# A change to a kernel

A Trainium2 kernel in raw Bass. Each change is traced through the code before it is run; then its result is given, and at the end why.

## The kernel

This version passes the check below. Parts that the changes do not touch are left out, as marked.

~~~python
from contextlib import ExitStack
import concourse.bass as bass
from concourse import mybir
F32 = mybir.dt.float32
BF16 = mybir.dt.bfloat16
I32 = mybir.dt.int32
U32 = mybir.dt.uint32
ALU = mybir.AluOpType
ACT = mybir.ActivationFunctionType
AX_X = mybir.AxisListType.X
P = 128
# ... lines 12 to 19 stand in the diff
    NX = a["L0_ffn_gate_w"].shape[1]
    NB = -(-N // P)
    NPAD = NB * P
    LAST = N - (NB - 1) * P
    KD = D // P
    UE = TPU * P
    NU = -(-E // UE)
    GROUPS = -(-NU // RING)
    NUP = GROUPS * RING
    UC = -(-(NUP + 1) // P)
    NCOL = UC * P * TPU
    ND = a["L1_gnn_weight"].shape[0]
# ... lines 32 to 35 left out
    with ctx:
        def sb(name, shape, dt=F32):
            return ctx.enter_context(nc.sbuf_tensor(name, shape, dt))
        def sem(name):
            return ctx.enter_context(nc.semaphore(name))
# ... lines 41 to 49 left out
        t3_rows = t3_d.rearrange("(n r) d -> n (r d)", r=ND)
        ident = sb("ident", [P, P])
# ... lines 52 to 57 left out
        dis = sb("dis", [P, NB])
        src_idx = sb("src_idx", [P, NCOL], I32)
        rel_idx = sb("rel_idx", [P, NCOL], I32)
        dst_t = sb("dst_t", [P, NCOL])
        w_t = sb("w_t", [P, NCOL])
        w_gcn = sb("w_gcn", [P, 3, KD, D])
        b_gcn = sb("b_gcn", [P, 3, D])
        gate = sb("gate", [P, 2, KD, NX])
        gate_b = sb("gate_b", [P, NX])
        w_rel = sb("w_rel", [P, KD, ND, D])
# ... lines 68 to 72 left out
        b2_sb = sb("b2_sb", [NX, 2, D])
        def moe_views(t, kf, f):
            n1, n2 = NX * KD * f, NX * kf * D
# ... lines 76 to 85 left out
        x_in = sb("x_in", [P, 2, D])
        s_sum = sb("s_sum", [P, D])
        s_tr = sb("s_tr", [P, KD, P])
        t_a = sb("t_a", [P, D])
        t_b = sb("t_b", [P, D])
# ... lines 91 to 96 stand in the diff
        acc = sb("acc", [P, D])
        hid = sb("hid", [P, 2, F0])
        gel = hid
# ... lines 100 to 108 stand in the diff
        exs = sb("exs", [P, 4])
        pr = sb("pr", [P, NX])
# ... lines 111 to 114 left out
        cw = sb("cw", [P, NX])
        cw_tr = sb("cw_tr", [NX, P])
        raw = [moe0[:, n * UC * UE:(n + 1) * UC * UE].rearrange("p (c j) -> p c j", c=UC) for n in range(9)]
        x_all = moe0[:, 0:NB * D].rearrange("p (b d) -> p b d", b=NB)
        ps = [ctx.enter_context(nc.psum_tensor(f"ps{n}", [P, 512], F32)) for n in range(8)]
# ... lines 120 to 140 left out
        src_t = early([P, NCOL])
# ... lines 142 to 152 left out
        before = sb("before", [P, 64, UC])
        cnt = sb("cnt", [P, 64])
        row = sb("row", [1, 8, 64])
        s_fill, s_load, s_const, s_cf, s_raw = sem("fill"), sem("edges_in"), sem("consts"), sem("floats"), sem("w_in")
        s_etr, s_cnt, s_cps, s_oh, s_deg, s_taken = (sem("edge_tr"), sem("counts"), sem("count_sums"),
                                                    sem("deg_onehot"), sem("deg_sum"), sem("tables_taken"))
# ... lines 159 to 164 stand in the diff
            def _(sp):
                sp.wait_ge(s_fill, 1)
                n = 0
                for name, dst, shift in (("dst", dst_r, 0), ("dst", dstn_r, 1), ("src", src_r, 0),
                                         ("edge_type_8", typ_r, 0), ("edge_weight", w_r, 0)):
                    flat = a[name]
                    sp.dma_start(dst[:, 0:UC - 1, :], flat[shift * UE:shift * UE + FULL].rearrange(
                        "(c p j) -> p c j", p=P, j=UE)).then_inc(s_load, 16)
                    at = shift * UE + FULL
# ... lines 174 to 182 left out
                sp.sem_inc(s_raw, 1)
# ... lines 184 to 201 left out
            def _(act):
                for m, w in enumerate(("L0_gnn_Wp", "L0_gnn_W1", "L0_gnn_W2")):
                    act.dma_start(w_gcn[:, m, :, :], a[w].rearrange("(k p) n -> p k n", p=P)).then_inc(s_misc, 16)
                for m, w in enumerate(("L0_gnn_bp", "L0_gnn_b1", "L0_gnn_b2")):
                    act.dma_start(b_gcn[:, m, :], a[w].partition_broadcast(P)).then_inc(s_misc, 16)
                act.dma_start(gate[:, 0, :, :], a["L0_ffn_gate_w"].rearrange("(k p) e -> p k e", p=P)).then_inc(s_misc, 16)
# ... lines 208 to 212 left out
                act.dma_start(b2_sb[:, 0, :], a["L0_ffn_b2"]).then_inc(s_misc, 16)
                act.dma_start(b2_sb[:, 1, :], a["L1_ffn_b2"]).then_inc(s_misc, 16)
                for r in range(ND):
                    act.dma_start(w_rel[:, :, r, :], a["L1_gnn_weight"][r].rearrange("(k p) n -> p k n", p=P)).then_inc(s_misc, 16)
                act.wait_ge(s_dv, 1)
                act.activation(deg_s[:, 0, :], deg[:, :], ACT.Sqrt).then_inc(s_ds, 1)
                act.wait_ge(s_misc, 16 * (3 + 3 + 1 + KD * NX + 1 + 2 + ND))
            @block.vector
            def _(dve):
# ... lines 222 to 234 left out
                dve.tensor_tensor(before[:, :, :], tmin[:, None, :].broadcast_to([P, 64, UC]),
                                  cnt[:, :, None].broadcast_to([P, 64, UC]), ALU.is_lt)
                dve.drain()
# ... lines 238 to 254 stand in the diff
                dve.tensor_scalar(hilo_i[:, :], dst_i[:, :], P - 1, None, ALU.bitwise_and)
                dve.drain()
                dve.tensor_copy(lo_b[:, :], hilo_i[:, :])
                dve.drain()
                dve.tensor_scalar(hilo_i[:, :], dst_i[:, :], P.bit_length() - 1, None, ALU.arith_shift_right)
# ... lines 260 to 264 left out
                A, C, NN, FL, T, T2 = 0, 1, 2, 3, 4, 5
# ... lines 266 to 320 left out
            def _(pe):
                pe.wait_ge(s_const, 1)
                pe.wait_ge(s_cf, 1)
# ... lines 324 to 330 stand in the diff
                pe.matmul(ps[0][0:1, 0:64], ones[:, :], cnt[:, :], start=True, stop=True).then_inc(s_cps, 1)
                with pe.Fori(0, NUP * TPU // 16) as g:
# ... lines 333 to 345 left out
        s_xz, s_x, s_xs, s_ve, s_sd = sem("x_padded"), sem("x_in"), sem("x_saved"), sem("var_all"), sem("std_all")
        s_ln, s_lt, s_lc, s_h, s_ho = sem("ln"), sem("ln_tr"), sem("ln_tr_sb"), sem("h0"), sem("h0_sb")
        s_hd = [sem(f"h0_saved{n}") for n in range(2)]
# ... lines 349 to 353 left out
        with nc.Block() as block:
            @block.sync
            def _(sp):
# ... lines 357 to 361 left out
                def save(b, par, g):
                    sp.wait_ge(s_ho, b + 1)
                    sp.dma_start(h0_d[bass.ds(b * P, P), :], h_out[:, par, :]).then_inc(s_hd[par], 16)
                    sp.dma_start(t1_d[bass.ds(b * P, P), :], t_out[:, par, :]).then_inc(s_hd[par], 16)
# ... lines 366 to 374 left out
            def _(act):
                act.wait_ge(s_ve, 1)
                act.activation(rstd_all[:, 1, :], rstd_all[:, 0, :], ACT.Sqrt).then_inc(s_sd, 1)
                def copy(b, par, g):
                    act.wait_ge(s_lt, b + 1)
                    act.copy(ln_tr[:, par, :, :].rearrange("p k n -> p (k n)"), ps[par][:, 0:D]).then_inc(s_lc, 1)
# ... lines 381 to 440 left out
        def flat(t):
            return t.rearrange("p a b -> p (a b)")
        def sweep(lag, body):
            def at(i):
# ... lines 445 to 453 left out
        slot_sems = [sem(f"ring_slot{k}") for k in range(SLOTS)]
        class Sums:
            def __init__(self, name, before):
                self.before = before
                self.free = sem(f"{name}_units_free")
                self.slot = slot_sems
                self.idx = sem(f"{name}_indices")
                self.idx_free = sem(f"{name}_indices_free")
                self.landed = sem(f"{name}_tiles_landed")
                self.oh = sem(f"{name}_onehot")
                self.mm = sem(f"{name}_products")
            def gather(self, pool, table, cols):
                pool.sem_inc(self.free, RING)
                groups = pool.value_load(params[0:1, 3, 0:1], min_val=GROUPS, max_val=GROUPS * NB + 1)
                pool.sem_inc(self.idx_free, 2)
                half = RING // 2
                with pool.Fori(0, groups) as i:
                    for h in range(2):
# ... lines 472 to 474 left out
                        pool.tensor_copy(idx_now[:, h * n:(h + 1) * n],
                                         cols[:, bass.ds((i % GROUPS) * SLOTS + h * n, n)]).then_inc(self.idx, 1)
                        pool.wait_ge(self.idx, i * 2 + (h + 1))
                        pool.nop(nofuse=True)
                        for u in range(h * half, (h + 1) * half):
                            pool.wait_ge(self.free, i * RING + (u + 1))
                            pool.nop(nofuse=True)
                            for k in range(u * TPU, (u + 1) * TPU):
                                pool.indirect_dma_start(ring[:, k, :], None, table,
                                                        bass.IndirectOffsetOnAxis(idx_now[:, k:k + 1], 0)).then_inc(self.slot[k], 16)
            def land(self, sp):
                groups = sp.value_load(params[0:1, 3, 0:1], min_val=GROUPS, max_val=GROUPS * NB + 1)
                with sp.Fori(0, groups) as i:
                    for k in range(SLOTS):
                        sp.wait_ge(self.slot[k], (i + groups * self.before + 1) * 16)
                        sp.sem_inc(self.landed, 1)
                        if (k + 1) % (SLOTS // 2) == 0:
                            sp.sem_inc(self.idx_free, 1)
            def load(self, eng, b, with_column=False):
                first = eng.value_load(params[0:1, 0, bass.ds(b, 1)], min_val=0, max_val=NUP * NB)
                count = eng.value_load(params[0:1, 1, bass.ds(b, 1)], min_val=1, max_val=NUP + 1)
# ... lines 496 to 504 left out
            def onehots(self, dve, b, weights):
                first, count, column = self.load(dve, b, True)
                dve.tensor_scalar(ids[:, :], iota[:, :], block_off[:, bass.ds(b, 1)], None, ALU.add)
                dve.drain()
# ... lines 509 to 581 stand in the diff
                dve.drain()
        class Load:
            def __init__(self, name, src, dst):
                self.src, self.dst, self.s = src, dst, sem(f"{name}_loaded")
            def issue(self, act, b):
                if not isinstance(b, int) or b > 0:
                    act.wait_ge(self.s, b * 16)
# ... lines 589 to 595 stand in the diff
            @block.sync
# ... lines 597 to 604 left out
            def _(pool):
                sums1.gather(pool, t1_d, src_idx[:, :])
            @block.scalar
            def _(act):
# ... lines 609 to 615 stand in the diff
                    if live(-1):
                        load_h0.issue(act, i + 1)
                sweep(1, body)(act)
                act.wait_ge(s_h1d, 32 * NB)
            @block.tensor
# ... lines 621 to 669 stand in the diff
                else:
                    dve.tensor_copy(lg[:, :], ps[2][:, D:D + NX])
                dve.drain()
                dve.tensor_reduce(nmx[:, 1:2], lg[:, :], AX_X, ALU.max)
# ... lines 674 to 679 stand in the diff
                dve.tensor_scalar(pr[:, :], ex[:, :], exs[:, 1:2], None, ALU.mult)
                dve.drain()
                dve.max(top[:, :], pr[:, :])
                dve.drain()
                dve.max_index(topi[:, :], top[:, :], pr[:, :])
                dve.drain()
                dve.tensor_copy(topf[:, :], topi[:, :])
                if self.which == 1:
                    dve.tensor_tensor(exs[:, 2:3], top[:, 0:1], top[:, 1:2], ALU.add)
                    dve.drain()
                    dve.tensor_scalar(exs[:, 3:4], exs[:, 2:3], 1e-12, None, ALU.max)
                    dve.drain()
                    dve.reciprocal(exs[:, 2:3], exs[:, 3:4])
                dve.drain()
                for n in range(2):
                    dve.tensor_scalar(cws[:, n, :], iota8[:, :], topf[:, n:n + 1], top[:, n:n + 1], ALU.is_equal, ALU.mult)
                dve.drain()
                if self.which == 1:
                    dve.tensor_tensor(pr[:, :], cws[:, 0, :], cws[:, 1, :], ALU.add)
                    dve.drain()
                    dve.tensor_scalar(cw[:, :], pr[:, :], exs[:, 2:3], None, ALU.mult)
# ... lines 701 to 707 stand in the diff
                        pe.wait_ge(self.hid, b * NX + (e - 1))
                    for k in range(KD):
                        m = pe.matmul(ps[3 + e % 2][:, 0:f], l_tr[:, k, :], self.w1[:, k, e, :], start=(k == 0), stop=(k == KD - 1))
                    m.then_inc(self.H, 1)
                def T(e):
                    pe.wait_ge(self.gel, b * NX + (e + 1))
                    for c in range(self.kf):
                        m = pe.transpose(ps[5][:, c * P:(c + 1) * P], gel[:, e % 2, c * P:(c + 1) * P], ident[:, :])
                    m.then_inc(self.T, 1)
                def Y(e):
                    pe.wait_ge(self.hT, b * NX + (e + 1))
                    if e >= 2:
                        pe.wait_ge(self.acc, b * NX + (e - 1))
# ... lines 721 to 756 stand in the diff
                    if e >= 2:
                        dve.wait_ge(self.gel, b * NX + (e - 1))
                    dve.tensor_tensor(hid[:, e % 2, 0:f], ps[3 + e % 2][:, 0:f], self.b1[:, e, :], ALU.add).then_inc(self.hid, 1)
                def acc_(e):
                    dve.wait_ge(self.Y, b * NX + (e + 1))
# ... lines 762 to 783 stand in the diff
                sums2.land(sp)
            @block.gpsimd
            def _(pool):
                sums2.gather(pool, t2_d, src_idx[:, :])
            @block.scalar
            def _(act):
# ... lines 790 to 816 stand in the diff
                act.wait_ge(s_x2d, 16 * NB)
# ... lines 818 to 884 stand in the diff
                for e in range(NX):
# ... lines 886 to 891 left out
            def _(pool):
                sums3.gather(pool, t3_d, rel_idx[:, :])
            @block.scalar
# ... lines 895 to 908 stand in the diff
                            act.dma_start(out[bass.ds((i - 1) * P, P), :], acc[:, :]).then_inc(s_yd, 16)
                sweep(1, body)(act)
                act.wait_ge(s_yd, 16 * NB)
            @block.tensor
            def _(pe):
# ... lines 914 to 952 stand in the diff
        "L0_ffn_gate_w", "L0_ffn_gate_b", "L0_ffn_W1", "L0_ffn_b1", "L0_ffn_W2", "L0_ffn_b2",
# ... lines 954 to 969 left out
~~~

## The check

Each version is built for the chip and then run in the instruction-level simulator with its race detector on. The run must end, and the outputs must be finite and agree with the reference within bounds. A version can fail by a data race, a semaphore race, a deadlock, NaN or inf, wrong values, a read of memory that it has not written, or a refusal by the build. The simulator fills memory that was never written with NaN and refuses most reads of bytes that still belong to an earlier tile. The race detector takes semaphore waits and drains, with what follows from them, as order. Queue order serves between TensorE's matmuls and transposes, except in the row-tile case below; on another engine it does not order a compute instruction's write after an earlier compute instruction's read, whatever the distance. It also counts as data races, when nothing orders them, two engines on one PSUM bank and 32-partition quadrant, reads included; two matmuls from different row tiles of one tiling mode into one bank and quadrant; and two Pool instructions in which different Q7 cores both read or both write the same 16 partitions, the cores being counted from each operand's start partition. A wait on an engine's compute instruction covers its earlier compute instructions. Most reads of SBUF or PSUM bytes last written under another tensor's name are refused, padding included.

## Change 1, to the kernel above

~~~diff
--- before.py
+++ after.py
@@ -12,8 +12,8 @@
 EPS = 1e-5
 NEG_SLOPE = 0.1
 SENTINEL = 8191
-RING = 8
-TPU = 2
+RING = 4
+TPU = 4
 def gnn_ffn_kernel(nc, a, out):
     N, D = a["x"].shape
     E = a["src"].shape[0]
@@ -91,6 +91,7 @@
         x_mid = sb("x_mid", [P, 2, D])
         l_mid = sb("l_mid", [P, D])
         l_tr = sb("l_tr", [P, KD, P])
+        l_tr_next = sb("l_tr_next", [P, KD, P])
         l2 = sb("l2", [P, D])
         l2_tr = sb("l2_tr", [P, KD, P])
         rel_out = sb("rel_out", [P, ND, D])
@@ -100,9 +101,10 @@
         hid_tr = sb("hid_tr", [P, 2, KF0, P])
         stat = sb("stat", [P, 6])
         mv = sb("mv", [P, 2])
-        ve = sb("ve", [P, 1])
-        sd = sb("sd", [P, 1])
-        rs = sb("rs", [P, 4])
+        ve = sb("ve", [P, 2])
+        half_bits = sb("half_bits", [P, 1], I32)
+        rs = sb("rs", [P, 8])
+        warm = sb("warm", [P, 1])
         lg = sb("lg", [P, NX])
         nmx = sb("nmx", [P, 2])
         ex = sb("ex", [P, NX])
@@ -159,6 +161,8 @@
         s_dv, s_ds, s_misc = sem("deg_ready"), sem("deg_root"), sem("weights_in")
         FULL = (UC - 1) * P * UE
         rest_rows = (E - FULL) // UE
+        JB = 4 // UC
+        assert JB * UC == 4 and JB * 2 == TPU
         rest = E - FULL - rest_rows * UE
         with nc.Block() as block:
             @block.sync
@@ -238,17 +242,21 @@
                 dve.tensor_tensor(before[:, 63, :], tmax[:, :], nmin[:, :], ALU.is_gt)
                 dve.drain()
                 dve.tensor_reduce(cnt[:, :], before[:, :, :], AX_X, ALU.add).then_inc(s_cnt, 1)
+                def turned(table, n):
+                    return ps[2 * table + n][:, :].rearrange("p (j u) -> p j u", j=JB)
                 def by_tile(t):
                     return t[:, :].rearrange("p (u j) -> p j u", j=TPU)
                 dve.wait_ge(s_etr, 4)
-                for j in range(TPU):
-                    dve.tensor_copy(by_tile(dst_t)[:, j, :], ps[j][:, :])
-                    dve.tensor_copy(by_tile(src_idx)[:, j, :], ps[2 + j][:, :])
-                    dve.tensor_copy(by_tile(w_t)[:, j, :], ps[6 + j][:, :])
-                    dve.tensor_scalar(by_tile(src_t)[:, j, :], ps[2 + j][:, :], float(ND), None, ALU.mult)
-                dve.drain()
-                for j in range(TPU):
-                    dve.tensor_tensor(by_tile(rel_idx)[:, j, :], by_tile(src_t)[:, j, :], ps[4 + j][:, :], ALU.add)
+                for n in range(2):
+                    js = slice(n * JB, (n + 1) * JB)
+                    dve.tensor_copy(by_tile(dst_t)[:, js, :], turned(0, n))
+                    dve.tensor_copy(by_tile(src_idx)[:, js, :], turned(1, n))
+                    dve.tensor_copy(by_tile(w_t)[:, js, :], turned(3, n))
+                    dve.tensor_scalar(by_tile(src_t)[:, js, :], turned(1, n), float(ND), None, ALU.mult)
+                dve.drain()
+                for n in range(2):
+                    js = slice(n * JB, (n + 1) * JB)
+                    dve.tensor_tensor(by_tile(rel_idx)[:, js, :], by_tile(src_t)[:, js, :], turned(2, n), ALU.add)
                 dve.drain().then_inc(s_taken, 1)
                 dve.tensor_copy(dst_i[:, :], dst_t[:, :])
                 dve.drain()
@@ -324,7 +332,8 @@
                 for n, t in enumerate((dst_f, src_f, typ_f, w_r)):
                     for j in range(TPU):
                         for c in range(UC):
-                            m = pe.transpose(ps[2 * n + j][:, c * P:(c + 1) * P], t[:, c, j * P:(j + 1) * P], ident[:, :])
+                            at = (j % JB) * UC + c
+                            m = pe.transpose(ps[2 * n + j // JB][:, at * P:(at + 1) * P], t[:, c, j * P:(j + 1) * P], ident[:, :])
                     m.then_inc(s_etr, 1)
                 pe.wait_ge(s_cnt, 1)
                 pe.wait_ge(s_taken, 1)
@@ -509,73 +518,69 @@
                 def unit(k, is_first):
                     unit_at = nc.s_assert_within(column + k, 0, NUP, skip_runtime_bounds_check_because="a block's units end at NUP")
                     for j in range(TPU):
-                        dve.wait_ge(self.mm, (first + b + k) * 2 + (j + 1))
-                        if j == 1 and not is_first:
+                        dve.wait_ge(self.mm, (first + b + k) * TPU + (j + 1))
+                        if j == TPU - 1 and not is_first:
                             dve.sem_inc(self.free, 1)
-                        col = bass.ds(unit_at * 2 + j, 1)
+                        col = bass.ds(unit_at * TPU + j, 1)
                         if weights:
                             m = dve.tensor_scalar(onehot[:, j, :], ids[:, :], dst_t[:, col], w_t[:, col], ALU.is_equal, ALU.mult)
                         else:
                             m = dve.tensor_scalar(onehot[:, j, :], ids[:, :], dst_t[:, col], None, ALU.is_equal)
                         m.then_inc(self.oh, 1)
                 self.each(dve, count, unit)
-                dve.wait_ge(self.mm, (first + b + count) * 2 + 2)
+                dve.wait_ge(self.mm, (first + b + count) * TPU + TPU)
             def products(self, pe, b):
                 first, count = self.load(pe, b)
                 def unit(k, is_first):
                     for j in range(TPU):
-                        pe.wait_ge(self.landed, (first + k) * 2 + (j + 1))
-                        pe.wait_ge(self.oh, (first + b + k) * 2 + (j + 1))
+                        pe.wait_ge(self.landed, (first + k) * TPU + (j + 1))
+                        pe.wait_ge(self.oh, (first + b + k) * TPU + (j + 1))
                         at = ((first + k) % RING) * TPU + j
                         pe.matmul(ps[0][:, 0:D], onehot[:, j, :], ring[:, bass.ds(at, 1), :].rearrange("p a d -> p (a d)"),
                                   start=(is_first and j == 0), stop=True, skip_group_check=True).then_inc(self.mm, 1)
                 self.each(pe, count, unit)
-        class Norm:
-            def __init__(self, name):
-                self.ve, self.sd = sem(f"{name}_var"), sem(f"{name}_std")
-            def on_dve(self, dve, b, src, dst):
-                dve.bn_stats(stat[:, :], src)
-                dve.drain()
-                dve.bn_aggr(mv[:, :], stat[:, :])
-                dve.drain()
-                dve.tensor_scalar(ve[:, :], mv[:, 1:2], EPS, None, ALU.add)
-                dve.drain().then_inc(self.ve, 1)
-                dve.wait_ge(self.sd, b + 1)
-                dve.reciprocal(rs[:, 0:1], sd[:, :])
-                dve.drain()
-                dve.scalar_tensor_tensor(out=rs[:, 1:2], in0=rs[:, 0:1], scalar=rs[:, 0:1], in1=ve[:, :], op0=ALU.mult, op1=ALU.mult)
-                dve.drain()
-                dve.tensor_scalar(rs[:, 2:3], rs[:, 1:2], -0.5, 1.5, ALU.mult, ALU.add)
-                dve.drain()
-                dve.tensor_tensor(rs[:, 3:4], rs[:, 2:3], rs[:, 0:1], ALU.mult)
-                dve.drain()
-                return dve.tensor_scalar(dst, src, mv[:, 0:1], rs[:, 3:4], ALU.subtract, ALU.mult)
-            def on_act(self, act, b):
-                act.wait_ge(self.ve, b + 1)
-                act.activation(sd[:, :], ve[:, :], ACT.Sqrt).then_inc(self.sd, 1)
+        def layer_norm(dve, src, dst):
+            dve.bn_stats(stat[:, :], src)
+            dve.drain()
+            dve.bn_aggr(mv[:, :], stat[:, :])
+            dve.drain()
+            dve.tensor_scalar(ve[:, 0:1], mv[:, 1:2], EPS, None, ALU.add)
+            dve.drain()
+            dve.tensor_scalar(ve[:, 1:2], ve[:, 0:1], -0.5, None, ALU.mult)
+            dve.tensor_scalar(half_bits[:, :], ve[:, 0:1].bitcast(I32), 1, None, ALU.arith_shift_right)
+            dve.drain()
+            dve.tensor_scalar(rs[:, 0:1].bitcast(I32), half_bits[:, :], -1.0, float(0x5f3759df), ALU.mult, ALU.add)
+            dve.drain()
+            for n in range(3):
+                dve.scalar_tensor_tensor(out=rs[:, 1:2], in0=rs[:, 0:1], scalar=rs[:, 0:1], in1=ve[:, 1:2], op0=ALU.mult, op1=ALU.mult)
+                dve.drain()
+                dve.scalar_tensor_tensor(out=rs[:, 0:1], in0=rs[:, 1:2], scalar=1.5, in1=rs[:, 0:1], op0=ALU.add, op1=ALU.mult)
+                dve.drain()
+            return dve.tensor_scalar(dst, src, mv[:, 0:1], rs[:, 0:1], ALU.subtract, ALU.mult)
         class Conv:
-            def __init__(self, name, m):
-                self.m = m
+            def __init__(self, name, m, bank):
+                self.m, self.bank = m, bank
                 self.sum, self.tr, self.trc, self.out = (sem(f"{name}_sum"), sem(f"{name}_sum_tr"),
                                                          sem(f"{name}_sum_tr_sb"), sem(f"{name}_conv"))
             def sum_dve(self, dve, b):
                 dve.scalar_tensor_tensor(out=s_sum[:, :], in0=flat(h_in[:, bass.ds(b % 2, 1), :]), scalar=dis[:, bass.ds(b, 1)],
                                          in1=ps[0][:, 0:D], op0=ALU.mult, op1=ALU.add).then_inc(self.sum, 1)
-            def on_pe(self, pe, b):
+            def turn_pe(self, pe, b):
                 pe.wait_ge(self.sum, b + 1)
                 for k in range(KD):
                     m = pe.transpose(ps[1][:, k * P:(k + 1) * P], s_sum[:, k * P:(k + 1) * P], ident[:, :])
                 m.then_inc(self.tr, 1)
+            def turned_act(self, act, b):
+                act.wait_ge(self.tr, b + 1)
+                act.copy(flat(s_tr[:, :, :]), ps[1][:, 0:D]).then_inc(self.trc, 1)
+            def product_pe(self, pe, b):
                 pe.wait_ge(self.trc, b + 1)
                 for k in range(KD):
-                    m = pe.matmul(ps[2][:, 0:D], s_tr[:, k, :], w_gcn[:, self.m, k, :], start=(k == 0), stop=(k == KD - 1))
+                    m = pe.matmul(ps[self.bank][:, 0:D], s_tr[:, k, :], w_gcn[:, self.m, k, :], start=(k == 0), stop=(k == KD - 1))
                 m.then_inc(self.out, 1)
-            def on_act(self, act, b):
-                act.wait_ge(self.tr, b + 1)
-                act.copy(flat(s_tr[:, :, :]), ps[1][:, 0:D]).then_inc(self.trc, 1)
             def out_dve(self, dve, b):
                 dve.wait_ge(self.out, b + 1)
-                dve.scalar_tensor_tensor(out=t_a[:, :], in0=ps[2][:, 0:D], scalar=dis[:, bass.ds(b, 1)],
+                dve.scalar_tensor_tensor(out=t_a[:, :], in0=ps[self.bank][:, 0:D], scalar=dis[:, bass.ds(b, 1)],
                                          in1=flat(h_in[:, bass.ds(b % 2, 1), :]), op0=ALU.mult, op1=ALU.add)
                 dve.drain()
                 dve.tensor_tensor(t_b[:, :], t_a[:, :], b_gcn[:, self.m, :], ALU.add)
@@ -589,7 +594,7 @@
                 act.dma_start(flat(self.dst[:, bass.ds(b % 2, 1), :]), self.src[bass.ds(b * P, P), :]).then_inc(self.s, 16)
             def wait(self, eng, b):
                 eng.wait_ge(self.s, b * 16 + 16)
-        sums1, conv1 = Sums("g1", 0), Conv("g1", 1)
+        sums1, conv1 = Sums("g1", 0), Conv("g1", 1, 2)
         load_h0 = Load("h0", h0_d, h_in)
         s_h1, s_h1d, s_moe0, s_moe1 = sem("h1"), sem("h1_saved"), sem("moe0_in"), sem("moe1_in")
         with nc.Block() as block:
@@ -609,7 +614,7 @@
                 load_h0.issue(act, 0)
                 def body(i, live):
                     if live(1):
-                        conv1.on_act(act, i - 1)
+                        conv1.turned_act(act, i - 1)
                         act.wait_ge(s_h1, i)
                         act.dma_start(h1_d[bass.ds((i - 1) * P, P), :], h_out[:, 0, :]).then_inc(s_h1d, 16)
                         act.dma_start(t2_d[bass.ds((i - 1) * P, P), :], t_out[:, 0, :]).then_inc(s_h1d, 16)
@@ -621,49 +626,51 @@
             def _(pe):
                 def body(i, live):
                     if live(1):
-                        conv1.on_pe(pe, i - 1)
+                        conv1.turn_pe(pe, i - 1)
                     if live(0):
                         sums1.products(pe, i)
+                    if live(1):
+                        conv1.product_pe(pe, i - 1)
                 sweep(1, body)(pe)
             @block.vector
             def _(dve):
-                dve.sem_inc(sums1.mm, 2)
+                dve.sem_inc(sums1.mm, TPU)
                 def body(i, live):
+                    if live(0):
+                        sums1.onehots(dve, i, False)
+                        load_h0.wait(dve, i)
+                        conv1.sum_dve(dve, i)
                     if live(1):
                         dve.wait_ge(s_h1d, (i - 1) * 32)
                         conv1.out_dve(dve, i - 1)
                         dve.tensor_copy(h_out[:, 0, :], t_b[:, :])
                         dve.tensor_scalar(t_out[:, 0, :], t_b[:, :], dis[:, bass.ds(i - 1, 1)], None, ALU.mult)
                         dve.drain().then_inc(s_h1, 1)
-                    if live(0):
-                        sums1.onehots(dve, i, False)
-                        load_h0.wait(dve, i)
-                        conv1.sum_dve(dve, i)
                 sweep(1, body)(dve)
         class Moe:
             def __init__(self, name, which, f, w1, w2, b1):
                 self.which, self.f, self.kf, self.w1, self.w2, self.b1 = which, f, f // P, w1, w2, b1
-                self.lt, self.ltc = sem(f"{name}_tokens_tr"), sem(f"{name}_tokens_tr_sb")
+                self.tok, self.lt, self.ltc, self.ltr = (sem(f"{name}_tokens"), sem(f"{name}_tokens_tr"),
+                                                         sem(f"{name}_tokens_tr_sb"), sem(f"{name}_tokens_for_experts"))
                 self.lg, self.lgs, self.ex = sem(f"{name}_logits"), sem(f"{name}_logits_sb"), sem(f"{name}_exps")
                 self.cw, self.cwt, self.cwtc = sem(f"{name}_weights"), sem(f"{name}_weights_tr"), sem(f"{name}_weights_tr_sb")
                 self.b2 = sem(f"{name}_biases2")
                 self.H, self.hid, self.gel, self.T = sem(f"{name}_H"), sem(f"{name}_hid"), sem(f"{name}_gelu"), sem(f"{name}_T")
                 self.hT, self.Y, self.acc = sem(f"{name}_T_sb"), sem(f"{name}_Y"), sem(f"{name}_acc")
-            def router_pe(self, pe, b):
+            def turn_pe(self, pe, b):
+                pe.wait_ge(self.tok, b + 1)
                 for k in range(KD):
                     m = pe.transpose(ps[1][:, k * P:(k + 1) * P], l_mid[:, k * P:(k + 1) * P], ident[:, :])
                 m.then_inc(self.lt, 1)
+            def turned_act(self, act, b):
+                act.wait_ge(self.lt, b + 1)
+                act.copy(flat(l_tr_next[:, :, :]), ps[1][:, 0:D]).then_inc(self.ltc, 1)
+            def logits_pe(self, pe, b):
                 pe.wait_ge(self.ltc, b + 1)
                 for k in range(KD):
-                    m = pe.matmul(ps[2][:, D:D + NX], l_tr[:, k, :], gate[:, self.which, k, :], start=(k == 0), stop=(k == KD - 1))
+                    m = pe.matmul(ps[2][:, D:D + NX], l_tr_next[:, k, :], gate[:, self.which, k, :], start=(k == 0), stop=(k == KD - 1))
                 m.then_inc(self.lg, 1)
-            def router_act(self, act, b):
-                act.wait_ge(self.lt, b + 1)
-                act.copy(flat(l_tr[:, :, :]), ps[1][:, 0:D]).then_inc(self.ltc, 1)
-                act.wait_ge(self.lgs, b + 1)
-                act.activation(ex[:, :], lg[:, :], ACT.Exp, bias=nmx[:, 0:1], accum_out=exs[:, 0:1])
-                act.drain().then_inc(self.ex, 1)
-            def router_dve(self, dve, b):
+            def logits_dve(self, dve, b):
                 dve.wait_ge(self.lg, b + 1)
                 if self.which == 0:
                     dve.tensor_tensor(lg[:, :], ps[2][:, D:D + NX], gate_b[:, :], ALU.add)
@@ -674,6 +681,17 @@
                 dve.drain()
                 dve.tensor_scalar(nmx[:, 0:1], nmx[:, 1:2], -1.0, None, ALU.mult)
                 dve.drain().then_inc(self.lgs, 1)
+            def exps_act(self, act, b):
+                act.wait_ge(self.lgs, b + 1)
+                act.activation(ex[:, :], lg[:, :], ACT.Exp, bias=nmx[:, 0:1], accum_out=exs[:, 0:1])
+                act.drain().then_inc(self.ex, 1)
+                act.activation(warm[:, :], ident[:, 0:1], ACT.Gelu)
+            def tokens_act(self, act, b):
+                if not isinstance(b, int) or b > 0:
+                    act.wait_ge(self.H, b * NX)
+                act.wait_ge(self.ltc, b + 1)
+                act.copy(flat(l_tr[:, :, :]), flat(l_tr_next[:, :, :])).then_inc(self.ltr, 1)
+            def router_dve(self, dve, b):
                 dve.wait_ge(self.ex, b + 1)
                 dve.reciprocal(exs[:, 1:2], exs[:, 0:1])
                 dve.drain()
@@ -701,7 +719,7 @@
                 else:
                     dve.tensor_tensor(cw[:, :], cws[:, 0, :], cws[:, 1, :], ALU.add)
                 dve.drain().then_inc(self.cw, 1)
-            def experts_pe(self, pe, b, h_free):
+            def experts_pe(self, pe, b, on, extra):
                 f = self.f
                 def H(e):
                     if e >= 2:
@@ -721,36 +739,43 @@
                     for c in range(self.kf):
                         m = pe.matmul(ps[6 + e % 2][:, 0:D], hid_tr[:, e % 2, c, :], self.w2[:, c, e, :], start=(c == 0), stop=(c == self.kf - 1))
                     m.then_inc(self.Y, 1)
-                h_free()
-                H(0)
-                H(1)
-                pe.wait_ge(self.cw, b + 1)
-                pe.transpose(ps[2][0:NX, 384:384 + P], cw[:, :], ident[:, :]).then_inc(self.cwt, 1)
-                pe.wait_ge(self.cwtc, b + 1)
-                pe.matmul(ps[2][:, 0:D], cw_tr[:, :], b2_sb[:, self.which, :], start=True, stop=True).then_inc(self.b2, 1)
-                T(0)
-                for e in range(1, NX):
-                    if e + 1 < NX:
+                if on:
+                    pe.wait_ge(self.ltr, b + 1)
+                    H(0)
+                for e in range(NX):
+                    if on and e + 1 < NX:
                         H(e + 1)
-                    Y(e - 1)
-                    T(e)
-                Y(NX - 1)
-            def experts_act(self, act, b):
+                    if on and e == 0:
+                        pe.wait_ge(self.cw, b + 1)
+                        pe.transpose(ps[2][0:NX, 384:384 + P], cw[:, :], ident[:, :]).then_inc(self.cwt, 1)
+                    if on and e == 1:
+                        pe.wait_ge(self.cwtc, b + 1)
+                        pe.matmul(ps[2][:, 0:D], cw_tr[:, :], b2_sb[:, self.which, :], start=True, stop=True).then_inc(self.b2, 1)
+                    if on and e:
+                        Y(e - 1)
+                    extra(e)
+                    if on:
+                        T(e)
+                if on:
+                    Y(NX - 1)
+            def experts_act(self, act, b, on, extra):
                 f = self.f
                 def gelu(e):
                     act.wait_ge(self.hid, b * NX + (e + 1))
                     act.activation(gel[:, e % 2, 0:f], hid[:, e % 2, 0:f], ACT.Gelu).then_inc(self.gel, 1)
-                def copy(e):
-                    act.wait_ge(self.T, b * NX + (e + 1))
-                    act.copy(flat(hid_tr[:, e % 2, 0:self.kf, :]), ps[5][:, 0:f]).then_inc(self.hT, 1)
-                gelu(0)
-                act.wait_ge(self.cwt, b + 1)
-                act.copy(cw_tr[:, :], ps[2][0:NX, 384:384 + P]).then_inc(self.cwtc, 1)
+                if on:
+                    gelu(0)
                 for e in range(NX):
-                    if e + 1 < NX:
+                    if on and e == 0:
+                        act.wait_ge(self.cwt, b + 1)
+                        act.copy(cw_tr[:, :], ps[2][0:NX, 384:384 + P]).then_inc(self.cwtc, 1)
+                    if on and e + 1 < NX:
                         gelu(e + 1)
-                    copy(e)
-            def experts_dve(self, dve, b, first):
+                    extra(e)
+                    if on:
+                        act.wait_ge(self.T, b * NX + (e + 1))
+                        act.copy(flat(hid_tr[:, e % 2, 0:self.kf, :]), ps[5][:, 0:f]).then_inc(self.hT, 1)
+            def experts_dve(self, dve, b, on, first, extra):
                 f = self.f
                 def hid_(e):
                     dve.wait_ge(self.H, b * NX + (e + 1))
@@ -762,22 +787,29 @@
                     dve.scalar_tensor_tensor(out=acc[:, :], in0=ps[6 + e % 2][:, 0:D], scalar=cw[:, e:e + 1], in1=acc[:, :],
                                              op0=ALU.mult, op1=ALU.add)
                     dve.drain().then_inc(self.acc, 1)
-                hid_(0)
-                hid_(1)
-                dve.wait_ge(self.b2, b + 1)
-                first()
-                for e in range(1, NX):
-                    if e + 1 < NX:
+                if on:
+                    hid_(0)
+                for e in range(NX):
+                    if on and e + 1 < NX:
                         hid_(e + 1)
-                    acc_(e - 1)
-                acc_(NX - 1)
-        sums2, conv2 = Sums("g2", 1), Conv("g2", 2)
+                    if on and e == 1:
+                        dve.wait_ge(self.b2, b + 1)
+                        first()
+                    if on and e:
+                        acc_(e - 1)
+                    extra(e)
+                if on:
+                    acc_(NX - 1)
+        sums2, conv2 = Sums("g2", 1), Conv("g2", 2, 0)
         load_h1, load_x = Load("h1", h1_d, h_in), Load("x", x_pad, x_in)
-        norm1, norm2 = Norm("n1"), Norm("n2")
         moe_a = Moe("m0", 0, F0, moe0_w1, moe0_w2, moe0_b1)
-        s_l1, s_x2, s_x2d, s_l2 = sem("l1"), sem("x2"), sem("x2_saved"), sem("l2")
-        s_l2t, s_l2c, s_rel, s_relc, s_reld = sem("l2_tr"), sem("l2_tr_sb"), sem("rel"), sem("rel_sb"), sem("rel_saved")
-        RP = ND * D // 512
+        s_x2d, s_l2, s_l2t, s_l2c = sem("x2_saved"), sem("l2"), sem("l2_tr"), sem("l2_tr_sb")
+        s_rel, s_relc, s_reld = sem("rel"), sem("rel_sb"), sem("rel_saved")
+        SUM_TURN, CONV, CONV_OUT, NORM, TOKENS, LOGITS, MAX = 0, 1, 2, 3, 4, 5, 6
+        L2_TURN = 1
+        relations = {e: [] for e in range(NX)}
+        for r in range(ND):
+            relations[max(2, NX - 1 - (ND - 1 - r) * (NX - 2) // ND)].append(r)
         with nc.Block() as block:
             @block.sync
             def _(sp):
@@ -790,27 +822,33 @@
                 load_h1.issue(act, 0)
                 load_x.issue(act, 0)
                 def body(i, live):
-                    if live(1):
-                        conv2.on_act(act, i - 1)
-                        norm1.on_act(act, i - 1)
                     if live(-1):
                         load_h1.issue(act, i + 1)
                         load_x.issue(act, i + 1)
                     if live(1):
-                        moe_a.router_act(act, i - 1)
+                        moe_a.exps_act(act, i - 1)
+                    def extra(e):
+                        if live(0):
+                            if e == SUM_TURN:
+                                conv2.turned_act(act, i)
+                            if e == TOKENS:
+                                moe_a.turned_act(act, i)
+                        if live(2):
+                            if e == L2_TURN:
+                                act.wait_ge(s_l2t, i - 1)
+                                act.copy(flat(l2_tr[:, :, :]), ps[1][:, D:2 * D]).then_inc(s_l2c, 1)
+                                act.wait_ge(s_reld, (i - 2) * 16)
+                            for r in relations[e]:
+                                act.wait_ge(s_rel, (i - 2) * ND + (r + 1))
+                                act.copy(rel_out[:, r, :], ps[6 + r % 2][:, D:2 * D]).then_inc(s_relc, 1)
+                    moe_a.experts_act(act, i - 1, live(1), extra)
+                    if live(0):
+                        moe_a.tokens_act(act, i)
                     if live(2):
-                        b = i - 2
-                        act.wait_ge(s_l2t, b + 1)
-                        act.copy(flat(l2_tr[:, :, :]), ps[1][:, D:2 * D]).then_inc(s_l2c, 1)
-                        act.wait_ge(s_reld, b * 16)
-                        for n in range(RP):
-                            act.wait_ge(s_rel, b * RP + (n + 1))
-                            act.copy(flat(rel_out[:, :, :])[:, n * 512:(n + 1) * 512], ps[3 + n % 2][:, :]).then_inc(s_relc, 1)
-                        act.wait_ge(s_relc, (b + 1) * RP)
-                        act.dma_start(t3_rows[bass.ds(b * P, P), :], flat(rel_out[:, :, :])).then_inc(s_reld, 16)
+                        act.wait_ge(s_relc, (i - 1) * ND)
+                        act.dma_start(t3_rows[bass.ds((i - 2) * P, P), :], flat(rel_out[:, :, :])).then_inc(s_reld, 16)
                     if live(1):
-                        moe_a.experts_act(act, i - 1)
-                        norm2.on_act(act, i - 1)
+                        act.wait_ge(moe_a.acc, i * NX)
                         act.dma_start(x2_d[bass.ds((i - 1) * P, P), :], acc[:, :]).then_inc(s_x2d, 16)
                 sweep(2, body)(act)
                 act.wait_ge(s_reld, 16 * NB)
@@ -818,67 +856,73 @@
             @block.tensor
             def _(pe):
                 def body(i, live):
-                    if live(1):
-                        conv2.on_pe(pe, i - 1)
                     if live(0):
                         sums2.products(pe, i)
-                    if live(1):
-                        pe.wait_ge(s_l1, i)
-                        moe_a.router_pe(pe, i - 1)
-                    if live(2):
-                        b = i - 2
-                        pe.wait_ge(s_l2, b + 1)
-                        for k in range(KD):
-                            m = pe.transpose(ps[1][:, D + k * P:D + (k + 1) * P], l2[:, k * P:(k + 1) * P], ident[:, :])
-                        m.then_inc(s_l2t, 1)
-                        pe.wait_ge(s_l2c, b + 1)
-                        for n in range(RP):
-                            if n >= 2:
-                                pe.wait_ge(s_relc, b * RP + (n - 1))
-                            for k in range(KD):
-                                m = pe.matmul(ps[3 + n % 2][:, :], l2_tr[:, k, :],
-                                              w_rel[:, k, :, :].rearrange("p r d -> p (r d)")[:, n * 512:(n + 1) * 512],
-                                              start=(k == 0), stop=(k == KD - 1))
-                            m.then_inc(s_rel, 1)
-                    if live(1):
-                        def h_free():
-                            if live(2):
-                                pe.wait_ge(s_relc, (i - 1) * RP)
-                        moe_a.experts_pe(pe, i - 1, h_free)
+                    def extra(e):
+                        if live(0):
+                            if e == SUM_TURN:
+                                conv2.turn_pe(pe, i)
+                            if e == CONV:
+                                conv2.product_pe(pe, i)
+                            if e == TOKENS:
+                                moe_a.turn_pe(pe, i)
+                            if e == LOGITS:
+                                moe_a.logits_pe(pe, i)
+                        if live(2):
+                            if e == L2_TURN:
+                                pe.wait_ge(s_l2, i - 1)
+                                for k in range(KD):
+                                    m = pe.transpose(ps[1][:, D + k * P:D + (k + 1) * P], l2[:, k * P:(k + 1) * P], ident[:, :])
+                                m.then_inc(s_l2t, 1)
+                            for r in relations[e]:
+                                pe.wait_ge(s_l2c, i - 1)
+                                pe.wait_ge(s_relc, (i - 2) * ND + max(r - 1, 0))
+                                for k in range(KD):
+                                    m = pe.matmul(ps[6 + r % 2][:, D:2 * D], l2_tr[:, k, :], w_rel[:, k, r, :],
+                                                  start=(k == 0), stop=(k == KD - 1))
+                                m.then_inc(s_rel, 1)
+                    moe_a.experts_pe(pe, i - 1, live(1), extra)
                 sweep(2, body)(pe)
             @block.vector
             def _(dve):
-                dve.sem_inc(sums2.mm, 2)
+                dve.sem_inc(sums2.mm, TPU)
                 def body(i, live):
-                    if live(1):
-                        conv2.out_dve(dve, i - 1)
-                        dve.scalar_tensor_tensor(out=t_a[:, :], in0=t_b[:, :], scalar=NEG_SLOPE, in1=t_b[:, :],
-                                                 op0=ALU.mult, op1=ALU.max)
-                        dve.drain()
-                        load_x.wait(dve, i - 1)
-                        dve.tensor_tensor(x_mid[:, 0, :], t_a[:, :], flat(x_in[:, bass.ds((i - 1) % 2, 1), :]), ALU.add)
-                        dve.drain()
-                        norm1.on_dve(dve, i - 1, x_mid[:, 0, :], l_mid[:, :])
-                        dve.drain().then_inc(s_l1, 1)
                     if live(0):
                         sums2.onehots(dve, i, False)
                         load_h1.wait(dve, i)
                         conv2.sum_dve(dve, i)
                     if live(1):
                         moe_a.router_dve(dve, i - 1)
+                    if live(2):
+                        layer_norm(dve, acc[:, :], l2[:, :])
+                        dve.drain().then_inc(s_l2, 1)
+                    def first():
                         dve.wait_ge(s_x2d, (i - 1) * 16)
-                        def first():
-                            dve.tensor_tensor(acc[:, :], ps[2][:, 0:D], x_mid[:, 0, :], ALU.add)
+                        dve.tensor_tensor(acc[:, :], ps[2][:, 0:D], x_mid[:, 0, :], ALU.add)
+                        dve.drain()
+                    def extra(e):
+                        if not live(0):
+                            return
+                        if e == CONV_OUT:
+                            conv2.out_dve(dve, i)
+                            dve.scalar_tensor_tensor(out=t_a[:, :], in0=t_b[:, :], scalar=NEG_SLOPE, in1=t_b[:, :],
+                                                     op0=ALU.mult, op1=ALU.max)
                             dve.drain()
-                        moe_a.experts_dve(dve, i - 1, first)
-                        norm2.on_dve(dve, i - 1, acc[:, :], l2[:, :])
-                        dve.drain().then_inc(s_l2, 1)
+                            load_x.wait(dve, i)
+                            dve.tensor_tensor(x_mid[:, 0, :], t_a[:, :], flat(x_in[:, bass.ds(i % 2, 1), :]), ALU.add)
+                            dve.drain()
+                        if e == NORM:
+                            layer_norm(dve, x_mid[:, 0, :], l_mid[:, :])
+                            dve.drain().then_inc(moe_a.tok, 1)
+                        if e == MAX:
+                            moe_a.logits_dve(dve, i)
+                    moe_a.experts_dve(dve, i - 1, live(1), first, extra)
                 sweep(2, body)(dve)
         sums3 = Sums("g3", 2)
         load_x2 = Load("x2", x2_d, x_in)
-        norm3 = Norm("n3")
         moe_b = Moe("m1", 1, F1, moe1_w1, moe1_w2, moe1_b1)
-        s_x3, s_l3, s_y, s_yd = sem("x3"), sem("l3"), sem("y"), sem("y_saved")
+        s_yd = sem("y_saved")
+        NORM3, TOKENS3, LOGITS3, MAX3 = 1, 3, 4, 5
         with nc.Block() as block:
             @block.sync
             def _(sp):
@@ -895,14 +939,18 @@
             def _(act):
                 load_x2.issue(act, 0)
                 def body(i, live):
-                    if live(1):
-                        norm3.on_act(act, i - 1)
                     if live(-1):
                         load_x2.issue(act, i + 1)
                     if live(1):
-                        moe_b.router_act(act, i - 1)
-                        moe_b.experts_act(act, i - 1)
-                        act.wait_ge(s_y, i)
+                        moe_b.exps_act(act, i - 1)
+                    def extra(e):
+                        if live(0) and e == TOKENS3:
+                            moe_b.turned_act(act, i)
+                    moe_b.experts_act(act, i - 1, live(1), extra)
+                    if live(0):
+                        moe_b.tokens_act(act, i)
+                    if live(1):
+                        act.wait_ge(moe_b.acc, i * NX)
                         if isinstance(i, int) and i - 1 == NB - 1:
                             act.dma_start(out[(NB - 1) * P:N, :], acc[0:LAST, :]).then_inc(s_yd, 16)
                         else:
@@ -914,39 +962,42 @@
                 pe.wait_ge(s_moe1, 16 * 3 * NX)
                 def body(i, live):
                     if live(0):
-                        if not isinstance(i, int) or i > 0:
-                            pe.wait_ge(s_x3, i)
                         sums3.products(pe, i)
-                    if live(1):
-                        pe.wait_ge(s_l3, i)
-                        moe_b.router_pe(pe, i - 1)
-                        moe_b.experts_pe(pe, i - 1, lambda: None)
+                    def extra(e):
+                        if live(0) and e == TOKENS3:
+                            moe_b.turn_pe(pe, i)
+                        if live(0) and e == LOGITS3:
+                            moe_b.logits_pe(pe, i)
+                    moe_b.experts_pe(pe, i - 1, live(1), extra)
                 sweep(1, body)(pe)
             @block.vector
             def _(dve):
-                dve.sem_inc(sums3.mm, 2)
+                dve.sem_inc(sums3.mm, TPU)
                 dve.wait_ge(s_moe1, 16 * 3 * NX)
                 def body(i, live):
-                    if live(1):
-                        x3 = flat(x_mid[:, bass.ds((i - 1) % 2, 1), :])
-                        norm3.on_dve(dve, i - 1, x3, l_mid[:, :])
-                        dve.drain().then_inc(s_l3, 1)
+                    def x3(b):
+                        return flat(x_mid[:, bass.ds(b % 2, 1), :])
                     if live(0):
                         sums3.onehots(dve, i, True)
                         load_x2.wait(dve, i)
-                        dve.scalar_tensor_tensor(out=flat(x_mid[:, bass.ds(i % 2, 1), :]), in0=ps[0][:, 0:D], scalar=0.0,
+                        dve.scalar_tensor_tensor(out=x3(i), in0=ps[0][:, 0:D], scalar=0.0,
                                                  in1=flat(x_in[:, bass.ds(i % 2, 1), :]), op0=ALU.max, op1=ALU.add)
-                        dve.drain().then_inc(s_x3, 1)
+                        dve.drain()
                     if live(1):
                         moe_b.router_dve(dve, i - 1)
+                    def first():
                         dve.wait_ge(s_yd, (i - 1) * 16)
-                        def first():
-                            dve.tensor_tensor(t_a[:, :], ps[2][:, 0:D], l_mid[:, :], ALU.add)
-                            dve.drain()
-                            dve.tensor_tensor(acc[:, :], t_a[:, :], x3, ALU.add)
-                            dve.drain()
-                        moe_b.experts_dve(dve, i - 1, first)
-                        dve.drain().then_inc(s_y, 1)
+                        dve.tensor_tensor(t_a[:, :], ps[2][:, 0:D], l_mid[:, :], ALU.add)
+                        dve.drain()
+                        dve.tensor_tensor(acc[:, :], t_a[:, :], x3(i - 1), ALU.add)
+                        dve.drain()
+                    def extra(e):
+                        if live(0) and e == NORM3:
+                            layer_norm(dve, x3(i), l_mid[:, :])
+                            dve.drain().then_inc(moe_b.tok, 1)
+                        if live(0) and e == MAX3:
+                            moe_b.logits_dve(dve, i)
+                    moe_b.experts_dve(dve, i - 1, live(1), first, extra)
                 sweep(1, body)(dve)
 _INS = ["x", "src", "dst", "edge_type_8", "edge_weight",
         "L0_gnn_Wp", "L0_gnn_bp", "L0_gnn_W1", "L0_gnn_b1", "L0_gnn_W2", "L0_gnn_b2",
~~~

### Trace

1. Hunks in order.
- `RING` 8→4, `TPU` 2→4: `UE` 512; `SLOTS` presumably `RING * TPU` = 16, definition left out.
- New `l_tr_next`, `half_bits`, `warm`; `ve`, `rs` widened; `sd` removed.
- `JB = 4 // UC` with an assert.
- Edge tables read from `ps[2*table+n]` through `turned`; the transposes are re-placed by `at`.
- `Sums` counts use `TPU`; `free` rises at `j == TPU - 1`.
- `Norm` replaced by VectorE-only `layer_norm`; `Conv` split, with a `bank`.
- Block 1: PE and VectorE reordered.
- `Moe` split; new `tok`, `ltr`; `extra(e)` hooks.
- Block 2: `conv2` on bank 0, relations into `ps[6 + r % 2][:, D:2*D]`, store waits on `moe_a.acc`.
- Block 3: same pattern; `s_x3`, `s_l3`, `s_y` removed.

2. The assert. The passing code copies `ps[j][:, :]` (512 columns) into `NCOL / TPU = UC*P` columns, so old `UC` = 4 and old `NUP` lies in 384..511. Doubling `UE` gives about 192..255, so `UC` = 2, `JB` = 2, and the assert holds; only an `NUP` of exactly 256 breaks it, and `E` is not printed. `at = (j % 2)*2 + c` matches `"p (j u) -> p j u"` with u = 256. The size of `onehot` and the rest of the edge loads are left out.

3. Sizes. `ps[1][:, D:2*D]` and `ps[2][:, D:D+NX]` beside column 384 allow D = 256; `iota8` and `top` suggest NX = 8. With NX = 8, ND = 8: r = 0..7 go to e = 2, 3, 4, 4, 5, 6, 7, 7. The new tensors take about 1 KiB a partition; the total cannot be formed.

4. `layer_norm` operands. An int32 shift by an immediate already has the form of the `hilo_i` lines; the second op computes in fp32 and writes int32. The Trainium skill, "DVE: scalar operands, raw-bit mode, write accounting and state across instructions", states that the ALU is fp32 and not exact past 2^24; on a value near 1e9 that costs about 64 low bits of the seed, which three Newton steps remove. Every dependent pair has a `dve.drain()` between.

5. Block 1, `s_sum`. VectorE trip i writes `s_sum` in `sum_dve(i)`. Is `turn_pe(i-1)`'s read done? `onehots(i)` ends on `mm` for the last product of block i, and PE issues `turn_pe(i-1)` before `products(i)`; a wait covers earlier instructions. Closed.

6. Block 1, `ps[0]`, `ps[1]`, `ps[2]`. `products(i)` follows `turn_pe(i-1)`, which waits `sum >= i`: bank 0 is free. `turn_pe(i)` follows `product_pe(i-1)`, which waited `trc >= i`: bank 1 is free. `product_pe(i)` writes bank 2; `out_dve(i-1)` reads it in VectorE trip i, after `sum_dve(i)`. PE trip i+1 runs `turn_pe(i)`, `products(i+1)`, `product_pe(i)`; `products(i+1)` waits `oh` from `onehots(i+1)`, which follows `out_dve(i-1)` and its drain. On the last trip, i+1 = NB, `live(0)` is false and `products` drops out.

7. That last trip by hand. PE trip NB: `turn_pe(NB-1)` waits `sum >= NB`; `product_pe(NB-1)` waits `trc >= NB`. VectorE trip NB-1: `sum_dve(NB-1)` raises `sum` to NB, and only afterwards `out_dve(NB-2)` reads `ps[2][:, 0:D]`. `trc >= NB` comes from `turned_act(NB-1)` in ScalarE trip NB, which follows ScalarE trip NB-1's `act.wait_ge(s_h1, i)` with i = NB-1. That value is raised by the drain after `out_dve(NB-2)`. The ScalarE queue closes it.

8. Block 1, `h_in`. `load_h0.issue(act, i + 1)` overwrites slot (i+1)%2, last read by `out_dve(i-1)`; it follows `act.wait_ge(s_h1, i)`. Ordered. No cycle: `s_h1 = i` needs `out >= i`, which needs `trc >= i`, raised earlier in the same ScalarE trip.

9. Block 2, `h_in` and `x_in`. `load_h1.issue(act, i + 1)` now opens the ScalarE trip. Slot (i+1)%2 was last read by VectorE in trip i-1 at e = 2 (`out_dve(i-1)`, the `x_in` add). ScalarE trip i-1 ran `moe_a.turned_act`, waiting `lt`, behind `tok`, raised at e = 3 after a drain. Covered.

10. Block 2, `ps[1]`. `conv2.turn_pe(i)` writes at e = 0, ScalarE copies; the `L2_TURN` transposes at e = 1 write `ps[1][:, D:2*D]`, same bank. `CONV` is also 1 and comes first: `product_pe` waits `trc >= i+1`. In trips NB and NB+1 there is no conv access. `moe_a.turn_pe` at e = 4 follows r = 0's `s_l2c` wait at e = 2. Bank 1 is clean.

11. Block 2, banks 6 and 7. `Y(e)` writes `ps[6 + e % 2][:, 0:D]`, `acc_(e)` on VectorE reads it; relation r is written to and copied by ScalarE from `ps[6 + r % 2][:, D:2*D]`. The Trainium skill, "PSUM — Partial Sum Buffer", states that two engines on one bank and quadrant collide even on disjoint columns, reads included. Trip i = 2, PE order: e = 1 `Y(0)` bank 6; e = 2 `H(3)`, `Y(1)` bank 7, then r = 0 into bank 6, `T(2)`.

12. Does r = 0's matmul follow `acc_(0)`? Its waits are `s_l2c >= 1` and `s_relc >= 0`. `s_l2c` descends from `s_l2`, raised before the experts, and ScalarE's earlier `gelu(2)` wait on `hid_(2)`. PE's `T(1)` waited `gel` for e = 1; `H(3)` waits `hid_(1)`; `Y(1)` has no `acc` wait (`e >= 2`) and its `hT` wait covers `hid_(2)` at most. VectorE order at e = 1: `hid_(2)`, `first()`, `acc_(0)`. Nothing PE waited on lies after `acc_(0)`. The write of r = 0 and the read in `acc_(0)` share bank 6, all quadrants, unordered: a data race, in every trip with `live(1)` and `live(2)`.

13. The same banks again. r = 1 at e = 3 writes bank 7; `Y(2)` waited `acc >= b*NX + 1`, that is `acc_(0)` only, while `acc_(1)` reads bank 7. With ND = 9 the first relations also land at e = 2, so r = 0 gives the same pair. The old code kept relations in banks 3 and 4 behind `h_free`.

14. Remaining places. `x_mid[:, 0, :]`: `first()` reads at e = 1 and drains before the write at e = 2. Block 3 `l_mid`: `first()` precedes `NORM3` at e = 1. `acc` store: `acc >= i*NX`, and `first()` waits `s_x2d`. `l_tr`: `tokens_act` waits `H >= b*NX`; `H(0)` waits `ltr`. `warm` is rewritten by ScalarE each trip, with `act.drain()` between. Bank 0 for `conv2`: `products(i+1)` waits `oh`, after `out_dve(i)`.

15. Weighing. Steps 2 to 10 close, with the edge loads and `onehot` size unseen. The bank-6 pair of step 12 has no semaphore path on any schedule and is met in block 2 at trip 2, before any output could be compared. The forecast is a data race on a PSUM bank.

Verdict before the run: it fails with a data race (chance of passing: 6 in 100).

### Result

The version failed with a data race.

~~~text
PsumBankConflict: PSUM bank conflict (core 0): PE WRITE(ps6) and the earlier DVE READ(ps6) both use PSUM bank 6, partitions 0-31, and nothing orders them: the earlier instruction is DVE instruction #2067 and engine PE is only synchronized with DVE instructions through #2065.
Prior Instruction I-4447 : DVE TensorScalarPtr wait:S[m0_Y]>=R[DVE_tmp_4427] out=[dt.float32@acc_set:[[256, 128], [1, 256]]] in=[dt.float32@ps6_set:[[512, 128], [1, 256]], dt.float32@cw_set:[[8, 128], [1, 1]], dt.float32@acc_set:[[256, 128], [1, 256]]] op0=AluOpType.mult reverse0=False op1=AluOpType.add reverse1=False apply_transpose=False is_tensor_scalar_addr=False is_scalar_tensor_tensor=True is_tensor_tensor_scan=False negate_second_output=False 
Current Instruction I-3120 :  PE Matmult wait:S[rel_sb]>=R[PE_tmp_3117] out=[dt.float32@ps6_set+256:[[512, 128], [1, 256]]] in=[dt.float32@w_rel_set:[[4096, 128], [1, 256]], dt.float32@l2_tr_set:[[256, 128], [1, 128]]] start_tensor_calc=True stop_tensor_calc=False tile_size=(128, 128) tile_position=(0, 0) 
~~~

## Trying a fix

Steps 12 and 13 found this fault. I-3120 is the first relation product into ps6, behind a `rel_sb` wait; I-4447, DVE #2067, is `acc_` reading ps6 after its `m0_Y` wait. PE knows VectorE only through #2065. A `moe_a.acc` wait covers both banks.

~~~diff
--- before.py
+++ after.py
@@ -878,4 +878,5 @@
                                 pe.wait_ge(s_l2c, i - 1)
                                 pe.wait_ge(s_relc, (i - 2) * ND + max(r - 1, 0))
+                                pe.wait_ge(moe_a.acc, (i - 1) * NX + (e if live(1) else 0))
                                 for k in range(KD):
                                     m = pe.matmul(ps[6 + r % 2][:, D:2 * D], l2_tr[:, k, :], w_rel[:, k, r, :],
~~~

At hook e, `Y(e - 1)` is already issued, so `acc_(e - 1)` can finish without the relation, and the wait closes no cycle. It orders products and their copies after both banks' reads. Later `Y` writes wait `hT`, raised after those copies. In the last trip no expert runs, so the count stays `(i - 1) * NX`. Remaining risks are unseen lines, and wrong values or later races that the first stop hid. Chance of passing: 82 in 100.

The patched version passed the check.

The pass bears out the cause: the added wait cures the race, with banks and hooks kept; the patched version was not run on a chip. It asks for one `acc_` more than bank reuse needs for r = 0, 1, 2 and 7: r = 0 now waits for `acc_(1)`, where `acc_(0)` would do. No other printed place shows the same slip.

## Why change 1 failed

The deciding rule is in the trace's quotation of the Trainium skill, "PSUM — Partial Sum Buffer": disjoint columns do not separate two engines on one bank and quadrant, and a colliding reader can get wrong data as well as an error status. Before the change, `Y` and `acc_` had banks 6 and 7 to themselves in block 2. A chip would be harmed whenever the write and the read overlap in time.

The trace in hindsight. The forecast was right, by the real cause. Steps 11 and 12 decided it: the waits before r = 0 reach `hid_(2)` but not `acc_(0)`. One count in step 4 is false: an fp32 value near 1e9 is spaced 64 to 128 apart, so the seed loses six or seven low bits, not 64; this did not bear on the verdict. Step 13's aside on ND = 9 is false in its plural: the formula puts only r = 0 at e = 2 there, and r = 1 at e = 3; its conclusion about r = 0 stands. Step 3 guessed D = 256 and NX = 8; the message confirms both (`acc_set` row 256, `cw_set` row 8), and the `w_rel_set` row 4096 = 2 × 8 × 256 gives ND = 8, with relations at e = 2, 3, 4, 4, 5, 6, 7, 7 as traced. Step 2's reservation about the unprinted `E` was not needed: the old `NUP` is a multiple of 8 and so at most 504, which keeps the new one at most 252; the build passed its assert. Step 13's second pair, r = 1 against `acc_(1)` on bank 7, was not reported by a run of its own; in the patched version the same wait, at hook 3, comes after `acc_(2)` and so orders it too.

To carry over. When a change packs a new matmul output into the free columns of a PSUM bank that another engine reads, follow the matmul's waits back and check that one of them comes after that engine's latest earlier access to the same quadrants of the bank, and that its next access there is ordered after the matmul; disjoint columns in the same quadrant give no protection.
